# A change to a kernel

A Trainium2 kernel in raw Bass. Each change is traced through the code before it is run; then its result is given, and at the end why.

## The inputs

From the reference program:

~~~python
kernel_name = 'mk_adaln_d1_jaxref_r8_a5ae19'
~~~

The reference program's inputs, by name, type and shape:

~~~text
L0_attn_x: float32 [2, 1024, 128]
L0_attn_in_proj_f: float32 [512, 128]
L0_attn_conv_w_f: float32 [256, 4]
L0_attn_conv_b_f: float32 [256]
L0_attn_x_proj_f: float32 [96, 256]
L0_attn_dt_w_f: float32 [256, 64]
L0_attn_dt_b_f: float32 [256]
L0_attn_A_log_f: float32 [256, 16]
L0_attn_D_f: float32 [256]
L0_attn_out_proj_f: float32 [128, 256]
L0_attn_in_proj_b: float32 [512, 128]
L0_attn_conv_w_b: float32 [256, 4]
L0_attn_conv_b_b: float32 [256]
L0_attn_x_proj_b: float32 [96, 256]
L0_attn_dt_w_b: float32 [256, 64]
L0_attn_dt_b_b: float32 [256]
L0_attn_A_log_b: float32 [256, 16]
L0_attn_D_b: float32 [256]
L0_attn_out_proj_b: float32 [128, 256]
L0_attn_ln_w: float32 [128]
L0_attn_ln_b: float32 [128]
L0_ffn_Wg: float32 [8, 128]
L0_ffn_W1: float32 [8, 128, 512]
L0_ffn_b1: float32 [8, 512]
L0_ffn_W2: float32 [8, 512, 128]
L0_ffn_b2: float32 [8, 128]
L0_c: float32 [2, 128]
L0_wmod: float32 [128, 768]
~~~

## The kernel

This version passes the check below. Parts that the changes do not touch are left out, as marked.

~~~python
import numpy as np
import concourse.bass as bass
from concourse import mybir
from contextlib import ExitStack
NB, L, D = 2, 1024, 128
DI, DS, DC, DR = 256, 16, 4, 64
E, TOPK, F = 8, 64, 512
P = 128
NH = DI // P
NBLK = L // P
CH = 512
NCH = L // CH
BPC = CH // P
XD = DR + 2 * DS
NU = 2 * NB
NG = NU * DS
NT = NG * NH
PAD = DC - 1
FC = F // P
NPAIR = E // 2
EPS = 1e-5
NBIAS = 2 * NH
WPARTS = [("a_log", 2 * NH * DS), ("dskip", 2 * NH),
          ("in_x", 2 * DI), ("in_z", 2 * DI), ("xproj", 2 * NH * XD), ("outproj", 2 * NH * D),
          ("wg", E), ("b1", E * FC), ("b2", E), ("bias", 2 * NBIAS), ("convc", 2 * NH * DC)]
WAT, WCOLS = {}, 0
# ... lines 27 to 29 left out
CONVW_COLS = 2 * DC * DI
FIRST_ITEMS = ([("B", 0), ("B", 1), ("BT", 0)]
               + [("DT", j) for j in range(4)] + [("DV", 0), ("DV", 1), ("DU", 2), ("DU", 3)])
LAST_ITEMS = [("YT", j) for j in range(4)] + [("O", j) for j in range(2)]
NORM_ITEMS = [("LT", 0), ("LT", 1), ("LG", 0), ("ST", 0), ("QT", 0), ("QE", 0), ("CT", 0), ("PS", 0)]
NORM_AT = {8: 0, 9: 1, 11: 2, 12: 3, 13: 4, 14: 5, 15: 6, 30: 7}
POW_AT = (9, 15)
NORM_ITEM_AT = {("LT", 0): 0, ("LT", 1): 1, ("LG", 0): 3, ("ST", 0): 7, ("QT", 0): 15, ("QE", 0): 16, ("CT", 0): 24,
                ("PS", 0): 26}
SOFTMAX_AT = 6
QUARTERS_AT, EXPERTS_AT, CUT_AT = 9, 18, 23
NQ = 4
QL = L // NQ
NR = TOPK // 8
NPICK = 2 * NR - 1
def parts_of(kind):
    return 4 if kind == "X" else 1 if kind in ("QT", "QE", "CT") else 2
def schedule():
    parts = [[] for _ in range(NT)]
    for u in range(NU):
        items = []
        if u + 1 < NU:
            items += [("X", 0, u + 1)]
            items += [(k, j, u - 1) for k, j in LAST_ITEMS] if u > 0 else [("Z", j, u) for j in range(4)]
            items += [("X", j, u + 1) for j in range(1, 4)]
            items += [("B", 0, u + 1), ("B", 1, u + 1), ("BT", 0, u + 1)]
            items += [("DT", j, u + 1) for j in range(4)] + [("Z", j, u + 1) for j in range(4)]
            items += [("DU", j, u + 1) for j in range(4)]
        at = NH * DS * u
        for it in items:
            for p in range(0, parts_of(it[0]), 2):
                parts[at] += [(it, p), (it, p + 1)]
                at += 1
        assert at <= NH * DS * (u + 1) - 2
    at = NH * DS * (NU - 1)
    for (k, j), t in NORM_ITEM_AT.items():
        parts[at + t] += [((k, j, 0), p) for p in range(parts_of(k))]
    for k, j in LAST_ITEMS:
        t = min(t for t in range(3, NH * DS) if not parts[at + t])
        parts[at + t] += [((k, j, NU - 2), 0), ((k, j, NU - 2), 1)]
    ends = [[it for it, p in row if p == parts_of(it[0]) - 1] for row in parts]
    return parts, [row[0] if row else None for row in ends]
PARTS, ENDS = schedule()
SP_AT = 22
GATES_AT, ADD_LN_AT = 9, (11, 13)
ORDER = [(k, j, 0) for k, j in FIRST_ITEMS]
ORDER += [it for it in ENDS if it is not None]
NLAST = len(ORDER)
ORDER += [(k, j, NU - 1) for k, j in LAST_ITEMS] + [(k, j, 1) for k, j in NORM_ITEMS]
NUMBER = {it: n for n, it in enumerate(ORDER)}
NFIRST = len(FIRST_ITEMS)
BY_ACT = ("B", "DT", "DU", "YT", "LT")
BY_DVE = ("DV", "X", "Z", "BT", "O", "LG", "ST", "QT", "QE", "CT", "PS")
def count_of(it, kinds):
    return sum(o[0] in kinds for o in ORDER[:NUMBER[it] + 1])
def product_at(e):
    u, t = divmod(e, DS * NH)
    if u + 1 == NU or t not in (SP_AT + 1, SP_AT + 2):
        return None
    return t - SP_AT - 1
def build_block(nc, x_d, mod_d, wpack_d, bcast_d, dtw_d, w1_d, w2_d, crow_d, out_d):
    fp32 = mybir.dt.float32
    ALU = mybir.AluOpType
    ACT = mybir.ActivationFunctionType
    AX = mybir.AxisListType
    ctx = ExitStack()
    with ctx:
        def sb(name, shape):
            return ctx.enter_context(nc.sbuf_tensor(name, shape, fp32))
        def pb(name, shape):
            return ctx.enter_context(nc.psum_tensor(name, shape, fp32))
        def sem(name):
            return ctx.enter_context(nc.semaphore(name))
# ... lines 103 to 106 left out
        bias3 = ctx.enter_context(nc.sbuf_tensor("bias3", [3, 2, NH, P], mybir.dt.bfloat16))
        ones3 = ctx.enter_context(nc.sbuf_tensor("ones3", [3, 1], mybir.dt.bfloat16))
        part16 = ctx.enter_context(nc.sbuf_tensor("part16", [P, 2, NBIAS], mybir.dt.bfloat16))
# ... lines 110 to 115 left out
        area2 = sb("area2", [P, 2, 2, NBLK, DI])
        duT = [area2[:, p, 0] for p in range(2)]
        gz = [area2[:, p, 1] for p in range(2)]
        bT = sb("bT", [P, 2, NBLK, DS])
        pre = sb("pre", [P, NH, L])
        xdbl = sb("xdbl", [XD, L])
        th = sb("th", [P, CH])
        dA = sb("dA", [P, 3, L])
        dBuT = sb("dBuT", [P, 2, NBLK, DI])
        hc = sb("hc", [P, 3, L])
        area3 = sb("area3", [P, 6 + NH, L])
        hs = area3[:, 0:3, :]
        Cb = area3[:, 3:6, :]
        yg = area3[:, 6:6 + NH, :]
        du = yg
        wtap = sb("wtap", [P, 2, DC, DI])
        Aneg = sb("Aneg", [P, 2, NH, DS])
        dskip = sb("dskip", [P, 2, NH, P])
        ident = sb("ident", [P, P])
        ones = sb("ones", [1, P])
        scT = sb("scT", [P, 4, NB])
        modT = sb("modT", [P, 6, NB])
        g0 = sb("g0", [P, NB, D])
        g1 = sb("g1", [P, NB, D])
        b2g = sb("b2g", [P, NB, E])
        st = sb("st", [P, NB * NBLK, 6])
        mv = sb("mv", [P, NB * NBLK, 2])
        rstd = sb("rstd", [P, NB * NBLK])
        mhalf = sb("mhalf", [P, NB * NBLK])
        upto = ctx.enter_context(nc.sbuf_tensor("upto", [P, P], mybir.dt.bfloat16))
        ones16 = ctx.enter_context(nc.sbuf_tensor("ones16", [P, P], mybir.dt.bfloat16))
        marks = ctx.enter_context(nc.sbuf_tensor("marks", [P, NBLK, 2, E], mybir.dt.bfloat16))
# ... lines 148 to 150 left out
        def bank(it):
            n = NUMBER[it]
            if n >= NLAST:
                return [pro, dBu[1]][(n - NLAST) % 2]
            if n < NFIRST:
                return [pro, yT[:, 0, 0:BPC], yT[:, 0, BPC:NBLK], yT[:, 1, 0:BPC], yT[:, 1, BPC:NBLK]][n % 5]
            return pro
        def flat(b):
            return b[:, :] if len(b.shape) == 2 else b.rearrange("p n t -> p (n t)")
        def wait_x(eng, half, c, u):
            if u == 0:
                eng.wait_ge(x0_ready, half + 1)
            else:
                wait_item(eng, "X", half * NCH + c, u)
# ... lines 165 to 192 left out
        bias_ready = sem("bias_ready")
        gab_kept = sem("gab_kept")
        pro_ready = sem("pro_ready")
        item_act = sem("item_act")
        item_dve = sem("item_dve")
        tanh_ready = sem("tanh_ready")
        delta_ready = sem("delta_ready")
        du_ready = sem("du_ready")
        c_stored = sem("c_stored")
        cb_ready = [sem(f"cb_ready{i}") for i in range(3)]
        da_ready = sem("da_ready")
        dbut_ready = sem("dbut_ready")
        dbu_ready = sem("dbu_ready")
        scan_done = sem("scan_done")
        hc_done = sem("hc_done")
        last_hc = sem("last_hc_done")
        yacc_done = sem("yacc_done")
        gate_done = sem("gate_done")
        act_step = sem("act_step")
        dve_step = sem("dve_step")
        var_ready = sem("var_ready")
        rstd_ready = sem("rstd_ready")
        lnx_ready = sem("lnx_ready")
        exp_ready = sem("exp_ready")
        sm_ready = sem("sm_ready")
# ... lines 218 to 231 left out
        gelu_ready = sem("gelu_ready")
        turned = sem("onehot_turned")
        kept_act = sem("onehot_kept_act")
        kept_dve = sem("onehot_kept_dve")
# ... lines 236 to 241 left out
        s_out = sem("out_stored")
        def w(name, n=None):
            return wp[:, WAT[name]:WAT[name] + (dict(WPARTS)[name] if n is None else n)]
        def down_bank(q):
            return dBu[0] if q % 2 == 0 else dBu[2]
        def up_bank(q):
            return flat(yT[:, 0, q % 2 * BPC:(q % 2 + 1) * BPC])
        def dtb(dr, half):
            at = WAT["bias"] + NBIAS + dr * NH + half
            return wp[:, at:at + 1]
        def unit(u):
            return u // 2, u % 2, u % 2
        def wait_item(eng, *it):
            if it[0] in BY_ACT:
                eng.wait_ge(item_act, count_of(it, BY_ACT))
            else:
                eng.wait_ge(item_dve, count_of(it, BY_DVE))
        def chunks(u):
            return range(NCH) if u % 2 == 0 else range(NCH - 1, -1, -1)
        def wait_delta(eng, half, u):
            if u == 0:
                wait_item(eng, "DT", half * NCH + NCH - 1, 0)
            else:
                eng.wait_ge(delta_ready, NH * (u - 1) + half + 1)
        def xh(half):
            return yT[:, half].rearrange("p n t -> p (n t)")
# ... lines 268 to 322 left out
        def _(sp):
            def load_x(b):
                sp.dma_start(x[:, b], x_d[b].rearrange("(n p) d -> p n d", p=P)).then_inc(s_x[b], 16)
# ... lines 326 to 333 left out
            for g in range(NG):
# ... lines 335 to 341 left out
                if g == NG - DS // 2:
                    wait_item(sp, "X", 3, NU - 1)
                    sp.wait_ge(var_ready, 2)
                    wait_item(sp, "LG", 0, 0)
                    for dst, lo, hi in ((w2a, 0, 4), (w2b, 4, 6), (w2c, 6, 8)):
                        sp.dma_start(dst, w2_d[lo:hi].rearrange("e (c p) h -> p e c h", p=P)).then_inc(s_w2, 16)
                sp.dma_start(Cb[:, g % 3, :], crow_d[u, s:s + 1, :].partition_broadcast(P)).then_inc(cb_ready[g % 3], 16)
            sp.wait_ge(dbu_ready, NCH * NT)
            sp.dma_start(w1s, w1_d.rearrange("e h f -> h e f")).then_inc(s_w1, 16)
            for b in range(NB):
# ... lines 352 to 380 left out
            def pool_du(half, u):
                _, _, par = unit(u)
                wait_delta(g_, half, u)
                for c in range(NCH):
                    wait_item(g_, "X", half * NCH + c, u)
                g_.tensor_tensor(du[:, half, :], delta[par][:, half, :], xc[par][:, half, :],
                                 ALU.mult).then_inc(du_ready, 1)
            pows = [0]
            def rstd_pow(b):
                pows[0] += 1
                g_.wait_ge(var_ready, pows[0])
                rs = slice(b * NBLK, (b + 1) * NBLK)
                g_.tensor_tensor(rstd[:, rs], rstd[:, rs], mhalf[:, rs], ALU.pow).then_inc(rstd_ready, 1)
# ... lines 394 to 414 left out
        def _(act):
            cnt = [0]
            def then_wait(ins):
                cnt[0] += 1
                ins.then_inc(act_step, 1)
                act.wait_ge(act_step, cnt[0])
# ... lines 421 to 427 left out
            def modulate(b):
                act.wait_ge(xn_turned, b + 1)
                for c in range(NCH):
                    src = yT[:, 0, c * BPC:(c + 1) * BPC].rearrange("p n t -> p (n t)") if b == 0 else dBu[1 + c][:, :]
                    last = nc.scalar.activation(hT[:, b, PAD + c * CH:PAD + (c + 1) * CH], src, ACT.Identity,
                                                bias=modT[:, 0, b:b + 1], scale=modT[:, 1, b:b + 1])
                last.then_inc(ht_ready, 1)
            modulate(0)
            def item_a(kind, j, u):
                b, dr, par = unit(u)
                it = (kind, j, u)
                src = flat(bank(it))
                half, c = divmod(j, NCH)
                if kind not in ("DV", "BT", "O", "LG", "ST", "QT", "QE", "CT", "PS"):
                    act.wait_ge(pro_ready, NUMBER[it] + 1)
                if kind in ("X", "Z"):
                    nc.scalar.activation(th[:, :], src, ACT.Tanh).then_inc(tanh_ready, 1)
                elif kind == "B":
                    if u > 0:
                        act.wait_ge(c_stored, 16 * u)
                    nc.scalar.activation(xdbl[:, j * CH:(j + 1) * CH], src[0:XD, :], ACT.Copy).then_inc(item_act, 1)
                elif kind == "DT":
                    dst, func = (delta[par], ACT.Softplus) if u == 0 else (pre, ACT.Identity)
                    nc.scalar.activation(dst[:, half, c * CH:(c + 1) * CH], src, func,
                                         bias=dtb(dr, half)).then_inc(item_act, 1)
                elif kind == "DU":
                    nc.scalar.activation(duT[par][:, c * BPC:(c + 1) * BPC, half * P:(half + 1) * P],
                                         src.rearrange("p (n d) -> p n d", n=BPC), ACT.Copy).then_inc(item_act, 1)
                elif kind == "LT":
                    nc.scalar.activation(lnT[:, u, j * CH:(j + 1) * CH], src, ACT.Identity, bias=modT[:, 3, u:u + 1],
                                         scale=modT[:, 4, u:u + 1]).then_inc(item_act, 1)
                elif kind == "YT":
                    nc.scalar.activation(yg[:, half, c * CH:(c + 1) * CH], src, ACT.Copy).then_inc(item_act, 1)
            def softplus(u):
                _, _, par = unit(u)
                wait_item(act, "DT", NH * NCH - 1, u)
                for half in range(NH):
                    nc.scalar.activation(delta[par][:, half, :], pre[:, half, :], ACT.Softplus).then_inc(delta_ready, 1)
            def exp_tile(e):
                u, s, half = e // (DS * NH), e // NH % DS, e % NH
                _, dr, par = unit(u)
                if s == 0:
                    wait_delta(act, half, u)
                if e >= 3:
                    act.wait_ge(scan_done, NCH * (e - 2))
                nc.scalar.activation(dA[:, e % 3, :], delta[par][:, half, :], ACT.Exp,
                                     scale=Aneg[:, dr, half, s:s + 1]).then_inc(da_ready, 1)
            def scale_block(g, n):
                u, s = divmod(g, DS)
                _, _, par = unit(u)
                return nc.scalar.activation(dBuT[:, g % 2, n, :], duT[par][:, n, :], ACT.Copy,
                                            scale=bT[:, par, n, s:s + 1])
            def scale_blocks(g, i):
                u = g // DS
                c = chunks(u)[i]
                if g % DS == 0 and i == 0:
                    wait_item(act, "DU", 3, u)
                    if u == 0:
                        wait_item(act, "DV", 1, 0)
                    wait_item(act, "BT", 0, u)
                if g >= 2:
                    freed = list(chunks((g - 2) // DS)).index(c)
                    act.wait_ge(dbu_ready, NCH * (NH * (g - 1) - 1) + freed + 1)
                for n in range(c * BPC, (c + 1) * BPC):
                    last = scale_block(g, n)
                last.then_inc(dbut_ready, 1)
            def logits_exp(b):
                wait_item(act, "LG", 0, b)
                rs = slice(b * NBLK, (b + 1) * NBLK)
                nc.scalar.activation(lg[:, rs, :], lg[:, rs, :], ACT.Exp).then_inc(exp_ready, 1)
# ... lines 498 to 507 left out
                act.wait_ge(taps_ready, half + 1)
                nc.scalar.activation(th0[half], xc[0][:, half, :], ACT.Tanh).then_inc(th0_ready, 1)
            nc.scalar.preload_act_table(ACT.Softplus)
            for k, j in FIRST_ITEMS:
                if (k, j) == ("DU", 2):
                    act.wait_ge(others_ready, 1)
                    exp_tile(0)
                item_a(k, j, 0)
            scale_blocks(0, 0)
            scale_blocks(1, 0)
            for e in range(NT):
                g, half = divmod(e, NH)
                if e + 1 < NT:
                    exp_tile(e + 1)
                first = g + 1 < NG and (g + 1) % DS == 0
                if half == 0:
                    if g + 1 < NG:
                        scale_blocks(g + 1, 0 if first else 1)
                else:
                    if first:
                        scale_blocks(g + 1, 1)
                    if g + 2 < NG and (g + 2) % DS != 0:
                        scale_blocks(g + 2, 0)
                if e and ENDS[e - 1] is not None:
                    item_a(*ENDS[e - 1])
                if e % (DS * NH) == SP_AT and g // DS + 1 < NU:
                    softplus(g // DS + 1)
                if e == NH * DS * (NU - 1) + SOFTMAX_AT - 1:
                    logits_exp(0)
            for k, j in LAST_ITEMS:
                item_a(k, j, NU - 1)
            def gathered_tokens(b):
                act.wait_ge(gathered, b + 1)
                nc.scalar.activation(exT[:, b, :], dBu[0][:, :], ACT.Identity,
                                     bias=modT[:, 3, b:b + 1], scale=modT[:, 4, b:b + 1]).then_inc(ext_ready, 1)
            def slots_softmax(b):
                act.wait_ge(slots_shifted, b + 1)
                nc.scalar.activation(slg[:, b], slg[:, b], ACT.Exp).then_inc(slots_exp, 1)
            def keep_turned(b, m):
                q, c = divmod(m, NCH)
                act.wait_ge(turned, b * 2 * NPAIR + m + 1)
                nc.scalar.activation(onehotT[:, b, q, c * BPC:(c + 1) * BPC, :], yT[:, 1, c * BPC:(c + 1) * BPC],
                                     ACT.Copy).then_inc(kept_act, 1)
            def keep_down(b, q):
                act.wait_ge(down_ready, b * NPAIR + q + 1)
                for e in (2 * q, 2 * q + 1):
                    last = nc.scalar.activation(eoT[:, e, :], down_bank(q)[:, e % 2 * TOPK:(e % 2 + 1) * TOPK], ACT.Identity,
                                                bias=b2g[:, b, e:e + 1], scale=modT[:, 5, b:b + 1])
                last.then_inc(eot_ready, 1)
            def hidden(b, q):
                act.wait_ge(up_ready, b * NPAIR + q + 1)
                if q >= 2:
                    act.wait_ge(down_ready, b * NPAIR + q - 1)
                for i in range(2):
                    for c in range(FC):
                        at = (i * FC + c) * TOPK
                        last = nc.scalar.activation(hid[:, q % 2, i, c, :], up_bank(q)[:, at:at + TOPK],
                                                    ACT.Gelu_apprx_tanh, bias=b1c[:, 2 * q + i, c:c + 1])
                last.then_inc(gelu_ready, 1)
            def keep_eo(b, q):
                act.wait_ge(gcol_ready, 1)
                act.wait_ge(eo_turned, b * NPAIR + q + 1)
                nc.scalar.activation(eo[:, b, q, :], down_bank(q)[:, P:2 * P], ACT.Copy,
                                     scale=gcol[:, b, q:q + 1]).then_inc(eo_ready, 1)
# ... lines 572 to 603 left out
        def _(dve):
            cnt = [0]
            def step(ins):
                cnt[0] += 1
                ins.then_inc(dve_step, 1)
                dve.wait_ge(dve_step, cnt[0])
            def x_stats(b):
                rows = range(b * NBLK, (b + 1) * NBLK)
                rs = slice(b * NBLK, (b + 1) * NBLK)
                dve.wait_ge(s_x[b], 16)
                for n in rows:
                    last = nc.vector.bn_stats(st[:, n, :], x[:, b, n % NBLK, :])
                step(last)
                for n in rows:
                    last = nc.vector.bn_aggr(mv[:, n, :], st[:, n, :])
                step(last)
                nc.vector.tensor_scalar(rstd[:, rs], mv[:, rs, 1], EPS, None, ALU.add).then_inc(xvar_ready, 1)
            def x_norm(b):
                dve.wait_ge(xrstd_ready, b + 1)
                for n in range(NBLK):
                    r = b * NBLK + n
                    last = nc.vector.tensor_scalar(acc[:, b, n, :], x[:, b, n, :], mv[:, r, 0:1], rstd[:, r:r + 1],
                                                   ALU.subtract, ALU.mult)
                last.then_inc(xn_ready, 1)
# ... lines 628 to 641 left out
            nc.vector.tensor_scalar(modT[:, 1, :], modT[:, 1, :], 1.0, None, ALU.add)
            nc.vector.tensor_scalar(modT[:, 4, :], modT[:, 4, :], 1.0, None, ALU.add).then_inc(modt_ready, 1)
            nc.vector.tensor_copy(part16[:, 0, :], biasc).then_inc(scaled_ready, 1)
            def first_taps(half):
                dve.wait_ge(acc0_ready, half + 1)
                for k in range(DC - 2, -1, -1):
                    back = DC - 1 - k
                    ins = nc.vector.scalar_tensor_tensor(xc[0][:, half, back:L], xh(half)[:, 0:L - back],
                                                         convc[:, 0, half, k:k + 1], xc[0][:, half, back:L],
                                                         ALU.mult, ALU.add)
                    if k:
                        step(ins)
                    else:
                        ins.then_inc(taps_ready, 1)
            def first_x(half):
                dve.wait_ge(th0_ready, half + 1)
                nc.vector.scalar_tensor_tensor(xc[0][:, half, :], th0[half], 1.0, xc[0][:, half, :],
                                               ALU.add, ALU.mult).then_inc(x0_ready, 1)
            def first_du(half):
                wait_delta(dve, half, 0)
                nc.vector.tensor_tensor(du[:, half, :], delta[0][:, half, :], xc[0][:, half, :],
                                        ALU.mult).then_inc(du_ready, 1)
            def bias_parts():
                dve.wait_ge(scaled_ready, 1)
                step(nc.vector.tensor_copy(part32[:, :, 0], part16[:, 0, :]))
                step(nc.vector.tensor_tensor(part32[:, :, 2], biasc, part32[:, :, 0], ALU.subtract))
                step(nc.vector.tensor_copy(part16[:, 1, :], part32[:, :, 2]))
                step(nc.vector.tensor_copy(part32[:, :, 1], part16[:, 1, :]))
                nc.vector.tensor_tensor(part32[:, :, 2], part32[:, :, 2], part32[:, :, 1],
                                        ALU.subtract).then_inc(parts_ready, 1)
            def keep_gate_rows():
                dve.wait_ge(gab_ready, 1)
                nc.vector.tensor_copy(gtemp[:, 0, :], dBu[0][:, 0:NB * D]).then_inc(gab_kept, 1)
            def first_high_blocks():
                wait_item(dve, "BT", 0, 0)
                wait_item(dve, "DV", 1, 0)
                wait_item(dve, "DU", 3, 0)
                for n in range(NBLK // 2, NBLK):
                    last = nc.vector.tensor_scalar(dBuT[:, 0, n, :], duT[0][:, n, :], bT[:, 0, n, 0:1], None, ALU.mult)
                last.then_inc(high0_ready, 1)
            def tap_weights():
                dve.wait_ge(s_cw, 16)
                for dr in range(2):
                    for k in range(DC):
                        last = nc.vector.scalar_tensor_tensor(wtap[:, dr, k, :], convw[:, dr, k, :], 0.5, inx[:, dr, :],
                                                              ALU.mult, ALU.mult)
                last.then_inc(weights_ready, 1)
            def other_weights():
                nc.vector.tensor_scalar(wz, wz, 0.5, None, ALU.mult)
                dve.wait_ge(aexp_ready, 1)
                nc.vector.tensor_scalar(Aneg[:, :, :, :], Aneg[:, :, :, :], -1.0, None, ALU.mult)
                dve.wait_ge(s_c, 10)
                for dr in range(2):
                    for half in range(NH):
                        at = WAT["dskip"] + dr * NH + half
                        last = nc.vector.tensor_scalar(dskip[:, dr, half, :], ident[:, :], wp[:, at:at + 1], None, ALU.mult)
                last.then_inc(others_ready, 1)
            def clamp_gate(out, g, sign, size):
                step(nc.vector.tensor_scalar(sign, g, 0.0, 2.0, ALU.is_ge, ALU.mult))
                step(nc.vector.scalar_tensor_tensor(size, g, -1.0, g, ALU.mult, ALU.max))
                step(nc.vector.tensor_scalar(size, size, 0.25, None, ALU.max))
                step(nc.vector.scalar_tensor_tensor(out, sign, -1.0, size, ALU.add, ALU.mult))
            def gates():
                dve.wait_ge(gab_kept, 1)
                clamp_gate(gtemp[:, 0, :], gtemp[:, 0, :], gtemp[:, 1, :], gtemp[:, 2, :])
                dve.wait_ge(s_v, 32)
                for b in range(NB):
                    ga = gtemp[:, 0, b * D:(b + 1) * D]
                    nc.vector.tensor_tensor(g1[:, b, :], ga, lnw, ALU.mult)
                    step(nc.vector.tensor_tensor(g0[:, b, :], ga, lnb, ALU.mult))
                clamp_gate(modT[:, 5, :], modT[:, 5, :], scT[:, 0, :], scT[:, 1, :])
                for b in range(NB):
                    nc.vector.tensor_scalar(b2g[:, b, :], w("b2"), modT[:, 5, b:b + 1], None, ALU.mult)
            def add_ln_b(b):
                step(nc.vector.tensor_tensor(x[:, b], x[:, b], g0[:, b:b + 1, :].to_broadcast([P, NBLK, D]), ALU.add))
            def item_v(kind, j, u):
# ... lines 718 to 729 left out
                elif kind == "DV":
                    dve.wait_ge(pro_ready, NUMBER[it] + 1)
                    nc.vector.tensor_copy(duT[par][:, c * BPC:(c + 1) * BPC, half * P:(half + 1) * P],
                                          src.rearrange("p (n d) -> p n d", n=BPC)).then_inc(item_dve, 1)
                elif kind == "BT":
                    dve.wait_ge(pro_ready, NUMBER[it] + 1)
# ... lines 736 to 752 left out
                elif kind == "QE":
# ... lines 754 to 757 left out
                    nc.vector.tensor_tensor(fold.rearrange("p (q k) -> p q k", q=2), lists[:, 0:2, :], others,
                                            ALU.max).then_inc(item_dve, 1)
                    wait_item(dve, *it)
                elif kind == "CT":
# ... lines 762 to 777 left out
                elif kind == "O":
                    dst = acc[:, b, j * BPC:(j + 1) * BPC, :].rearrange("p n d -> p (n d)")
                    dve.wait_ge(pro_ready, NUMBER[it] + 1)
                    if dr == 0:
# ... lines 782 to 784 left out
            def norm_stage(b, stage):
# ... lines 786 to 790 left out
                if stage in (0, 5):
                    for n in rows:
                        last = nc.vector.bn_stats(st[:, n, :], src[:, b, n % NBLK, :])
                    step(last)
                elif stage in (1, 6):
                    for n in rows:
                        last = nc.vector.bn_aggr(mv[:, n, :], st[:, n, :])
                    step(last)
                    nc.vector.tensor_scalar(rstd[:, rs], mv[:, rs, 1], EPS, None, ALU.add).then_inc(var_ready, 1)
                elif stage in (2, 7):
                    dve.wait_ge(rstd_ready, 2 * b + (1 if stage == 2 else 2))
                    if stage == 7 and b == 0:
                        dve.wait_ge(delta_ready, NH * (NU - 1))
                    dst = acc if stage == 2 else lnx
                    for r in rows:
                        last = nc.vector.tensor_scalar(dst[:, b, r % NBLK, :], src[:, b, r % NBLK, :], mv[:, r, 0:1],
                                                       rstd[:, r:r + 1], ALU.subtract, ALU.mult)
                    if stage == 2:
                        step(last)
                    else:
                        last.then_inc(lnx_ready, 1)
                elif stage == 3:
                    step(nc.vector.tensor_tensor(acc[:, b], acc[:, b], g1[:, b:b + 1, :].to_broadcast([P, NBLK, D]),
                                                 ALU.mult))
                elif stage == 4:
                    step(nc.vector.tensor_tensor(x[:, b], x[:, b], acc[:, b], ALU.add))
            def scan_chunk(e, i):
                u, q = e // (DS * NH), NCH * e + i
                c = chunks(u)[i]
                if i == 0:
                    dve.wait_ge(da_ready, e + 1)
                    if e >= 3:
                        dve.wait_ge(hc_done, e - 2)
                dve.wait_ge(dbu_ready, q + 1)
                if i:
                    dve.wait_ge(scan_done, q)
                lo, hi = c * CH, (c + 1) * CH
                if u % 2 == 0:
                    init = hs[:, e % 3, lo - 1:lo] if i else 0.0
                    nc.vector.tensor_tensor_scan(hs[:, e % 3, lo:hi], dA[:, e % 3, lo:hi], dBu[q % 3][:, :],
                                                 init, ALU.mult, ALU.add).then_inc(scan_done, 1)
                else:
                    init = hs[:, e % 3, hi:hi + 1] if i else 0.0
                    nc.vector.tensor_tensor_scan(hs[:, e % 3, lo:hi][:, ::-1], dA[:, e % 3, lo:hi][:, ::-1],
                                                 dBu[q % 3][:, ::-1], init, ALU.mult, ALU.add).then_inc(scan_done, 1)
            def gate(u, half):
                _, _, par = unit(u)
                dve.wait_ge(yacc_done, NH * DS * (u + 1) - (NH - 1 - half))
                wait_item(dve, "Z", 3, u)
                at = gz[par][:, :, half * P:(half + 1) * P]
                nc.vector.tensor_tensor(at, yT[:, half], at, ALU.mult).then_inc(gate_done, 1)
            def softmax(b):
                rs = slice(b * NBLK, (b + 1) * NBLK)
                dve.wait_ge(exp_ready, b + 1)
                step(nc.vector.tensor_reduce(lsum[:, rs], lg[:, rs, :], AX.X, ALU.add))
                step(nc.vector.reciprocal(lsum[:, rs], lsum[:, rs]))
                nc.vector.tensor_tensor(sm[:, b], lg[:, rs, :], lsum[:, rs].unsqueeze(2).to_broadcast([P, NBLK, E]),
                                        ALU.mult).then_inc(sm_ready, 1)
            def pick_quarters(b, k):
                r, marking = divmod(k, 2)
                src = smT if r == 0 else smW
                row = best4[:, 8 * r:8 * r + 8]
                if marking:
                    step(nc.vector.match_replace(smW, row, src, -1.0))
                elif k == NPICK - 1:
                    nc.vector.max(row, src).then_inc(quarters_ready, 1)
                else:
                    step(nc.vector.max(row, src))
            def pick_experts(b, k):
                r, marking = divmod(k, 2)
                src = fold if r == 0 else foldW
                row = best[:, 8 * r:8 * r + 8]
                if marking:
                    step(nc.vector.match_replace(foldW, row, src, -1.0))
                else:
                    step(nc.vector.max(row, src))
            def cut_rows(b):
                last = best[:, TOPK - 1:TOPK]
                nc.vector.tensor_copy(spread[:, 0, :], last.to_broadcast([E, P])).then_inc(cut_ready, 1)
                step(nc.vector.tensor_scalar(same, best, last, None, ALU.is_equal))
                step(nc.vector.tensor_reduce(room, same, AX.X, ALU.add))
                nc.vector.tensor_copy(spread[:, 1, :], room.to_broadcast([E, P])).then_inc(room_ready, 1)
            def build_onehot(b, ns):
                wait_item(dve, "PS", 0, b)
                for n in ns:
                    nc.vector.tensor_tensor(onehot[:, b, n, :].rearrange("p (e k) -> p e k", e=E),
                                            posT[:, b, n, :].unsqueeze(2).to_broadcast([P, E, TOPK]),
                                            iotak[:, :].unsqueeze(1).to_broadcast([P, E, TOPK]),
                                            ALU.is_equal).then_inc(onehot_ready, 1)
            def slots_shift(b):
                slogits = dBu[0][:, 0:NPAIR * E].rearrange("p (q e) -> p q e", e=E)
                dve.wait_ge(slogits_ready, b + 1)
                step(nc.vector.tensor_reduce(smax[:, b], slogits, AX.X, ALU.max))
                nc.vector.tensor_tensor(slg[:, b], slogits, smax[:, b].unsqueeze(2).to_broadcast([P, NPAIR, E]),
                                        ALU.subtract).then_inc(slots_shifted, 1)
            def slots_weights(b):
                dve.wait_ge(slots_exp, b + 1)
                step(nc.vector.tensor_reduce(smax[:, b], slg[:, b], AX.X, ALU.add))
                step(nc.vector.reciprocal(smax[:, b], smax[:, b]))
                step(nc.vector.tensor_tensor(gtmp[:, b], slg[:, b], emask[:, :, :], ALU.mult))
                step(nc.vector.tensor_reduce(gcol[:, b], gtmp[:, b], AX.X, ALU.add))
                ins = nc.vector.tensor_tensor(gcol[:, b], gcol[:, b], smax[:, b], ALU.mult)
                if b == 0:
                    ins.then_inc(gcol_ready, 1)
                else:
                    step(ins)
            def add_experts(b):
                for c in range(NCH):
                    dve.wait_ge(scattered, NCH * b + c + 1)
                    ns = slice(c * BPC, (c + 1) * BPC)
                    nc.vector.tensor_tensor(x[:, b, ns, :], yT[:, 0, ns, :], x[:, b, ns, :], ALU.add).then_inc(x2_ready, 1)
            bias_parts()
# ... lines 903 to 911 left out
            tap_weights()
            item_v("BT", 0, 0)
            for half in range(NH):
                first_du(half)
            item_v("DV", 0, 0)
            item_v("DV", 1, 0)
            first_high_blocks()
            for e in range(NT):
                g, half = divmod(e, NH)
                u, s = divmod(g, DS)
                scan_chunk(e, 0)
                if u > 0 and e % (NH * DS) in (1, 2):
                    gate(u - 1, e % (NH * DS) - 1)
                if e and ENDS[e - 1] is not None:
                    item_v(*ENDS[e - 1])
                scan_chunk(e, 1)
                if e == GATES_AT:
                    gates()
                if e in ADD_LN_AT:
                    add_ln_b(ADD_LN_AT.index(e))
                if e - NH * DS * (NU - 2) in NORM_AT:
                    norm_stage(0, NORM_AT[e - NH * DS * (NU - 2)])
                if u == NU - 1:
                    t = e % (NH * DS)
                    if t == SOFTMAX_AT:
                        softmax(0)
                    elif QUARTERS_AT <= t < QUARTERS_AT + NPICK // 3:
                        for k in range(3 * (t - QUARTERS_AT), 3 * (t - QUARTERS_AT) + 3):
                            pick_quarters(0, k)
# ... lines 941 to 945 left out
            def last_product():
                e = NT - 1
                dve.wait_ge(cb_ready[(NG - 1) % 3], 16 * ((NG - 1) // 3 + 1))
                dve.wait_ge(yacc_done, e - 2)
                dve.wait_ge(scan_done, NCH * NT)
                nc.vector.tensor_tensor(hc[:, e % 3, :], hs[:, e % 3, :], Cb[:, (NG - 1) % 3, :],
                                        ALU.mult).then_inc(last_hc, 1)
            def shifted_norm(b):
                rows = range(b * NBLK, (b + 1) * NBLK)
                for r in rows:
                    last = nc.vector.scalar_tensor_tensor(acc[:, b, r % NBLK, :], acc[:, b, r % NBLK, :], mv[:, r, 0:1],
                                                          g1[:, b, :], ALU.subtract, ALU.mult)
                step(last)
            def add_norm(b):
                rows = range(b * NBLK, (b + 1) * NBLK)
                dve.wait_ge(rstd_ready, 2 * b + 1)
                for r in rows:
                    last = nc.vector.scalar_tensor_tensor(x[:, b, r % NBLK, :], acc[:, b, r % NBLK, :], rstd[:, r:r + 1],
                                                          x[:, b, r % NBLK, :], ALU.mult, ALU.add)
                step(last)
# ... lines 966 to 996 left out
            def keep_down(b, q):
                dve.wait_ge(down_ready, b * NPAIR + q + 1)
                for e in (2 * q, 2 * q + 1):
                    last = nc.vector.tensor_scalar(eoT[:, e, :], down_bank(q)[:, e % 2 * TOPK:(e % 2 + 1) * TOPK], modT[:, 5, b:b + 1],
                                                   b2g[:, b, e:e + 1], ALU.mult, ALU.add)
                last.then_inc(eot_ready, 1)
            def keep_eo(b, q):
                dve.wait_ge(eo_turned, b * NPAIR + q + 1)
                nc.vector.tensor_scalar(eo[:, b, q, :], down_bank(q)[:, P:2 * P], gcol[:, b, q:q + 1], None,
                                        ALU.mult).then_inc(eo_ready, 1)
            for q in range(NPAIR):
                dve.wait_ge(turned, 2 * NPAIR + 2 * q + 2)
                nc.vector.tensor_copy(onehotT[:, 1, q, BPC:NBLK, :], yT[:, 1, BPC:NBLK]).then_inc(kept_dve, 1)
                if q:
                    keep_down(1, q - 1)
# ... lines 1012 to 1018 left out
        def _(pe):
            def mm(out, lhsT, rhs, start, stop):
                return nc.tensor.matmul(out, lhsT, rhs, start=start, stop=stop, skip_group_check=True)
            def turn(out, in_, start, idn=None):
                return nc.tensor.matmul(out, in_, ident[:, :] if idn is None else idn, start=start, stop=True,
                                        is_transpose=True, skip_group_check=True)
# ... lines 1025 to 1029 left out
            def turn_xn(b):
                pe.wait_ge(xn_ready, b + 1)
                for n in range(NBLK):
                    dst = yT[:, 0, n, :] if b == 0 else dBu[1 + n // BPC][:, n % BPC * P:(n % BPC + 1) * P]
                    last = turn(dst, acc[:, b, n, :], True)
                last.then_inc(xn_turned, 1)
# ... lines 1036 to 1046 left out
            def turn_parts():
                pe.wait_ge(parts_ready, 1)
                pe.wait_ge(modt_ready, 1)
                for k in range(NBIAS):
                    last = turn(pro[0:3, k * P:(k + 1) * P], part32[:, k, :], True)
                last.then_inc(parts_turned, 1)
            def item_t(it, part):
# ... lines 1054 to 1139 left out
                elif kind == "O":
                    if part == 0:
                        wait_item(pe, "YT", 3, u)
                    for i in (2 * part, 2 * part + 1):
                        n = j * BPC + i
                        o = dst[:, i * D:(i + 1) * D]
                        if dr == 0:
                            turn(o, hT[:, b, PAD + n * P:PAD + (n + 1) * P], True)
                        for h in range(NH):
                            last = mm(o, yg[:, h, n * P:(n + 1) * P], outproj[:, dr, h, :],
                                      dr == 1 and h == 0, h == NH - 1)
                if part == parts_of(kind) - 1:
                    last.then_inc(pro_ready, 1)
            def dbu_chunk(e, i):
                u, half = e // (DS * NH), e % NH
                g, q = e // NH, NCH * e + i
                c = chunks(u)[i]
                if e == 0 and i == 1:
                    pe.wait_ge(high0_ready, 1)
                elif half == 0:
                    pe.wait_ge(dbut_ready, max(NCH * g - 1, 0) + i + 1)
                if q >= 3:
                    pe.wait_ge(scan_done, q - 2)
                for k in range(BPC):
                    last = turn(dBu[q % 3][:, k * P:(k + 1) * P],
                                dBuT[:, g % 2, c * BPC + k, half * P:(half + 1) * P], True)
                last.then_inc(dbu_ready, 1)
            def y_start(u, half):
                _, dr, par = unit(u)
                if u > 0:
                    pe.wait_ge(gate_done, NH * (u - 1) + half + 1)
                for n in range(NBLK):
                    mm(yT[:, half, n, :], xc[par][:, half, n * P:(n + 1) * P], dskip[:, dr, half, :],
                       n % BPC == 0, True)
            def y_add(e):
                half = e % NH
                if e == NT - 1:
                    pe.wait_ge(last_hc, 1)
                else:
                    pe.wait_ge(hc_done, e + 1)
                for n in range(NBLK):
                    last = turn(yT[:, half, n, :], hc[:, e % 3, n * P:(n + 1) * P], False)
                last.then_inc(yacc_done, 1)
# ... lines 1183 to 1188 left out
            for k, j in FIRST_ITEMS[NCH:]:
                if (k, j) == ("DT", 0):
                    pe.wait_ge(s_v, 32)
                for part in range(parts_of(k)):
# ... lines 1193 to 1210 left out
            def gather(b, ns):
                for n in ns:
                    pe.wait_ge(onehot_ready, b * NBLK + n + 1)
                    last = mm(dBu[0][:, :], lnx[:, b, n, :], onehot[:, b, n, :], n == 0, n == NBLK - 1)
                if n == NBLK - 1:
                    last.then_inc(gathered, 1)
            def slot_logits(b):
                pe.wait_ge(ext_ready, b + 1)
                for q in range(NPAIR):
                    last = mm(dBu[0][:, q * E:(q + 1) * E], exT[:, b, q * P:(q + 1) * P], w("wg"), True, True)
                last.then_inc(slogits_ready, 1)
            def up(b, q):
                if q >= 2:
                    pe.wait_ge(gelu_ready, b * NPAIR + q - 1)
                for i in range(2):
                    for c in range(FC):
                        at = (i * FC + c) * TOPK
                        e = 2 * q + i
                        last = mm(up_bank(q)[:, at:at + TOPK], w1s[:, e, c * P:(c + 1) * P],
                                  exT[:, b, e * TOPK:(e + 1) * TOPK], True, True)
                last.then_inc(up_ready, 1)
            def down(b, q):
                pe.wait_ge(gelu_ready, b * NPAIR + q + 1)
                if q == 0:
                    pe.wait_ge(slots_shifted, b + 1)
                if q >= 2:
                    pe.wait_ge(eo_ready, b * NPAIR + q - 1)
                for i in range(2):
                    e = 2 * q + i
                    for c in range(FC):
                        last = mm(down_bank(q)[:, e % 2 * TOPK:(e % 2 + 1) * TOPK], w2s[e][:, c, :], hid[:, q % 2, i, c, :],
                                  c == 0, c == FC - 1)
                last.then_inc(down_ready, 1)
            def turn_onehot(b, m):
                q, c = divmod(m, NCH)
                if b == 0 and m >= 2:
                    pe.wait_ge(kept_act, m - 1)
                elif b == 1 and m < 2:
                    pe.wait_ge(kept_act, 2 * NPAIR)
                elif b == 1:
                    pe.wait_ge(kept_dve if c else kept_act, (0 if c else 2 * NPAIR) + m // 2)
                for n in range(c * BPC, (c + 1) * BPC):
                    last = turn(yT[:, 1, n, :], onehot[:, b, n, q * P:(q + 1) * P], True)
                last.then_inc(turned, 1)
            def turn_eo(b, q):
                pe.wait_ge(eot_ready, b * NPAIR + q + 1)
                last = turn(down_bank(q)[:, P:2 * P], eoT[:, 2 * q:2 * q + 2, :].rearrange("p e k -> p (e k)"), True)
                last.then_inc(eo_turned, 1)
            def experts(b):
                pe.wait_ge(x2_ready, 2)
                for q in range(NPAIR):
                    up(b, q)
                    turn_onehot(b, 2 * q)
                    turn_onehot(b, 2 * q + 1)
                    if q:
                        down(b, q - 1)
                    if q >= 2:
                        turn_eo(b, q - 2)
            def norm_items(items):
                for k, j in items:
                    for part in range(parts_of(k)):
                        item_t((k, j, 1), part)
# ... lines 1273 to 1334 left out
def kernel(**inputs):
# ... lines 1336 to 1338 left out
    def both(name, lay):
        return [lay(a[f"L0_attn_{name}_{d}"]) for d in "fb"]
    def halves(m):
        return m.reshape(NH, P, -1).transpose(1, 0, 2).reshape(P, -1)
# ... lines 1343 to 1355 left out
    aps = [nc.dram_tensor(k, v.shape, mybir.dt.from_np(v.dtype), kind="ExternalInput").ap() for k, v in arrays.items()]
    crow = nc.dram_tensor("c_rows", (NU, DS, L), mybir.dt.float32, kind="Internal").ap()
    out = nc.dram_tensor("out", (NB, L, D), mybir.dt.float32, kind="ExternalOutput").ap()
# ... lines 1359 to 1362 left out
~~~

## The check

Each version is built for the chip and then run in the instruction-level simulator with its race detector on. The run must end, and the outputs must be finite and agree with the reference within bounds. A version can fail by a data race, a semaphore race, a deadlock, NaN or inf, wrong values, a read of memory that it has not written, or a refusal by the build. The simulator fills memory that was never written with NaN and refuses most reads of bytes that still belong to an earlier tile.

## Change 1, to the kernel above

~~~diff
--- before.py
+++ after.py
@@ -45,22 +45,34 @@
 def parts_of(kind):
     return 4 if kind == "X" else 1 if kind in ("QT", "QE", "CT") else 2
 def schedule():
-    parts = [[] for _ in range(NT)]
+    parts, softplus_at = [[] for _ in range(NT)], [0] * (NU - 1)
     for u in range(NU):
         items = []
         if u + 1 < NU:
-            items += [("X", 0, u + 1)]
-            items += [(k, j, u - 1) for k, j in LAST_ITEMS] if u > 0 else [("Z", j, u) for j in range(4)]
-            items += [("X", j, u + 1) for j in range(1, 4)]
-            items += [("B", 0, u + 1), ("B", 1, u + 1), ("BT", 0, u + 1)]
-            items += [("DT", j, u + 1) for j in range(4)] + [("Z", j, u + 1) for j in range(4)]
-            items += [("DU", j, u + 1) for j in range(4)]
+            turned = [(k, j, u - 1) for k, j in LAST_ITEMS[0:4]]
+            added = [(k, j, u - 1) for k, j in LAST_ITEMS[4:6]]
+            early = [("X", 0, u + 1)]
+            z = [("Z", j, u + 1) for j in range(4)]
+            x = [("X", j, u + 1) for j in range(1, 4)]
+            steps = [("B", 0, u + 1), ("B", 1, u + 1), ("BT", 0, u + 1)] + [("DT", j, u + 1) for j in range(4)]
+            turns = [("DU", j, u + 1) for j in range(4)]
+            if u == 0:
+                items = early + [("Z", j, 0) for j in range(4)] + x + steps + [None, None] + z + turns
+            elif u + 2 < NU:
+                items = early + turned + x + steps + added + z + turns
+            else:
+                items = early + turned + added + z[0:2] + x + steps + [None, None] + turns + z[2:4]
         at = NH * DS * u
         for it in items:
+            if it is None:
+                at += 1
+                continue
+            if it[0] == "DT":
+                softplus_at[u] = at - NH * DS * u + 1
             for p in range(0, parts_of(it[0]), 2):
                 parts[at] += [(it, p), (it, p + 1)]
                 at += 1
-        assert at <= NH * DS * (u + 1) - 2
+        assert at <= NH * DS * (u + 1) - 1
     at = NH * DS * (NU - 1)
     for (k, j), t in NORM_ITEM_AT.items():
         parts[at + t] += [((k, j, 0), p) for p in range(parts_of(k))]
@@ -68,9 +80,12 @@
         t = min(t for t in range(3, NH * DS) if not parts[at + t])
         parts[at + t] += [((k, j, NU - 2), 0), ((k, j, NU - 2), 1)]
     ends = [[it for it, p in row if p == parts_of(it[0]) - 1] for row in parts]
-    return parts, [row[0] if row else None for row in ends]
-PARTS, ENDS = schedule()
-SP_AT = 22
+    return parts, [row[0] if row else None for row in ends], softplus_at
+PARTS, ENDS, SP_AT = schedule()
+BY_VECTOR = []
+for _u in range(NU - 1):
+    for _e in range(NH * DS * _u + SP_AT[_u], NH * DS * _u + SP_AT[_u] + 3):
+        BY_VECTOR.append((_e // NH + 2, 0) if _e % NH else (_e // NH + 1, 1))
 GATES_AT, ADD_LN_AT = 9, (11, 13)
 ORDER = [(k, j, 0) for k, j in FIRST_ITEMS]
 ORDER += [it for it in ENDS if it is not None]
@@ -82,11 +97,13 @@
 BY_DVE = ("DV", "X", "Z", "BT", "O", "LG", "ST", "QT", "QE", "CT", "PS")
 def count_of(it, kinds):
     return sum(o[0] in kinds for o in ORDER[:NUMBER[it] + 1])
+def by_scalar(g, i):
+    return NCH * g + i + 1 - sum(c <= (g, i) for c in [(0, 1)] + BY_VECTOR)
 def product_at(e):
     u, t = divmod(e, DS * NH)
-    if u + 1 == NU or t not in (SP_AT + 1, SP_AT + 2):
+    if u + 1 == NU or t - SP_AT[u] not in (1, 2):
         return None
-    return t - SP_AT - 1
+    return t - SP_AT[u] - 1
 def build_block(nc, x_d, mod_d, wpack_d, bcast_d, dtw_d, w1_d, w2_d, crow_d, out_d):
     fp32 = mybir.dt.float32
     ALU = mybir.AluOpType
@@ -202,6 +219,7 @@
         cb_ready = [sem(f"cb_ready{i}") for i in range(3)]
         da_ready = sem("da_ready")
         dbut_ready = sem("dbut_ready")
+        vector_scaled = sem("blocks_scaled_by_vector")
         dbu_ready = sem("dbu_ready")
         scan_done = sem("scan_done")
         hc_done = sem("hc_done")
@@ -517,21 +535,25 @@
             scale_blocks(1, 0)
             for e in range(NT):
                 g, half = divmod(e, NH)
-                if e + 1 < NT:
+                u, t = divmod(e, DS * NH)
+                ahead = u + 1 < NU and t == SP_AT[u]
+                if e + 1 < NT and not (u + 1 < NU and t == SP_AT[u] + 1):
                     exp_tile(e + 1)
+                if ahead:
+                    exp_tile(e + 2)
                 first = g + 1 < NG and (g + 1) % DS == 0
                 if half == 0:
-                    if g + 1 < NG:
+                    if g + 1 < NG and (g + 1, 1) not in BY_VECTOR:
                         scale_blocks(g + 1, 0 if first else 1)
                 else:
                     if first:
                         scale_blocks(g + 1, 1)
-                    if g + 2 < NG and (g + 2) % DS != 0:
+                    if g + 2 < NG and (g + 2) % DS != 0 and (g + 2, 0) not in BY_VECTOR:
                         scale_blocks(g + 2, 0)
                 if e and ENDS[e - 1] is not None:
                     item_a(*ENDS[e - 1])
-                if e % (DS * NH) == SP_AT and g // DS + 1 < NU:
-                    softplus(g // DS + 1)
+                if ahead:
+                    softplus(u + 1)
                 if e == NH * DS * (NU - 1) + SOFTMAX_AT - 1:
                     logits_exp(0)
             for k, j in LAST_ITEMS:
@@ -679,6 +701,16 @@
                 for n in range(NBLK // 2, NBLK):
                     last = nc.vector.tensor_scalar(dBuT[:, 0, n, :], duT[0][:, n, :], bT[:, 0, n, 0:1], None, ALU.mult)
                 last.then_inc(high0_ready, 1)
+            def scale_four(g, i):
+                u, s = divmod(g, DS)
+                _, _, par = unit(u)
+                c = chunks(u)[i]
+                freed = list(chunks((g - 2) // DS)).index(c)
+                dve.wait_ge(dbu_ready, NCH * (NH * (g - 1) - 1) + freed + 1)
+                for n in range(c * BPC, (c + 1) * BPC):
+                    last = nc.vector.tensor_scalar(dBuT[:, g % 2, n, :], duT[par][:, n, :], bT[:, par, n, s:s + 1],
+                                                   None, ALU.mult)
+                last.then_inc(vector_scaled, 1)
             def tap_weights():
                 dve.wait_ge(s_cw, 16)
                 for dr in range(2):
@@ -925,6 +957,8 @@
                 if e and ENDS[e - 1] is not None:
                     item_v(*ENDS[e - 1])
                 scan_chunk(e, 1)
+                if u + 1 < NU and 0 <= e % (DS * NH) - SP_AT[u] < 3:
+                    scale_four(*BY_VECTOR[3 * u + e % (DS * NH) - SP_AT[u]])
                 if e == GATES_AT:
                     gates()
                 if e in ADD_LN_AT:
@@ -1157,7 +1191,10 @@
                 if e == 0 and i == 1:
                     pe.wait_ge(high0_ready, 1)
                 elif half == 0:
-                    pe.wait_ge(dbut_ready, max(NCH * g - 1, 0) + i + 1)
+                    if (g, i) in BY_VECTOR:
+                        pe.wait_ge(vector_scaled, BY_VECTOR.index((g, i)) + 1)
+                    else:
+                        pe.wait_ge(dbut_ready, by_scalar(g, i))
                 if q >= 3:
                     pe.wait_ge(scan_done, q - 2)
                 for k in range(BPC):
~~~

### Trace

1. The diff, in order.
 - `schedule()` reorders the items of units 1 and 2, adds `None` holes, records `softplus_at`, and relaxes the assert to `- 1`.
 - `SP_AT` becomes a list, and `BY_VECTOR` names three (g, i) chunks per unit.
 - `by_scalar` is a new count, and `product_at` uses `SP_AT[u]`.
 - There is a new semaphore `vector_scaled`.
 - The Scalar loop issues one `exp_tile` early, skips the BY_VECTOR chunks and moves `softplus`.
 - `scale_four` is new on Vector, writing `dBuT` from `duT` and `bT`, and is called after `scan_chunk(e, 1)`.
 - `dbu_chunk` waits on `vector_scaled` or on the new count.

2. Slots, relative to each unit of 32.
 - u=0: X0 0-1, Z(0) 2-5, X1-3 6-11, B 12-13, BT 14, DT 15-18, holes 19-20, Z(1) 21-24, DU 25-28.
 - u=1: X0 0-1, YT(0) 2-5, X 6-11, B/BT 12-14, DT 15-18, O(0) 19-20, Z(2) 21-24, DU 25-28.
 - u=2: X0 0-1, YT(1) 2-5, O(1) 6-7, Z0-1 8-9, X1-3 10-15, B 16-17, BT 18, DT 19-22, holes 23-24, DU 25-28, Z2-3 29-30.
 - The last `at` is 29, 29 and 31, so the assert holds. `SP_AT` = [19, 19, 23].

3. Does the Scalar queue block on DU at a unit's start? `scale_blocks(16, 0)` is issued at e=30 and waits for DU 3. DU 3 sits in slot 28, so `item_a` handles it at e=29, ahead on the same queue. Units 1 and 2 match. No block arises there.

4. BY_VECTOR. For u=0, e=19, 20, 21 give (11,0), (11,1), (12,0). For u=1, e=51..53 give (27,0), (27,1), (28,0). For u=2, e=87..89 give (45,0), (45,1), (46,0). Scalar at e=19 (g=9, half 1) would do (11,0), at e=20 (11,1), at e=21 (12,0); all three are skipped. Each chunk has exactly one producer.

5. Counts. `by_scalar(0,0)` = 1, (1,0) = 3-1 = 2, (1,1) = 3; the old formula gives 1, 2, 3. After the first three vector chunks, (12,1) = 24+1+1-4 = 22. Scalar's count at that point is the 26 chunks through (12,1) less (0,1) and three, which is 22. `BY_VECTOR.index + 1` follows the order of the calls. The counts agree.

6. Does `scale_four` overwrite blocks that TensorE still reads? (11,0) waits `dbu_ready` >= 2*19+1 = 39, the read of g=9, half 1, chunk 0. (11,1) waits 40, and (12,0) waits 2*21+1 = 43. In unit 1 the index maps through `chunks` the same way. The next Scalar write of that `dBuT` slot waits on a later `dbu_ready`, which TensorE raises after its `vector_scaled` wait. The operands are fp32 SBUF with a [P,1] scalar, legal on Vector. The Scalar write of `duT` reaches Vector through `dbut_ready`, TensorE and `dbu_ready`.

7. Can the early exponential deadlock or overwrite? At e=19 `exp_tile(21)` waits `scan_done` >= 2*19 = 38, the scans through e=18. Those do not depend on any later Scalar instruction. e=20 then skips `exp_tile(21)`, so `da_ready` counts stay in order. At u=2 the same holds with 89. TensorE needs (11,0) for q=44, after scan_done 42 (e=20), and Vector supplies it at e=19. No cycle appears.

8. Moved Z. Z(3) writes `gz[1]`, which YT(1) reads. YT(1) occupies slots 2-5 and Z slots 8-9, 29-30, and `pro_ready` counts put the YT reads first. The internals of item_t and item_v are partly left out.

9. Moved O. In u=1, O(0) now comes after DT(2). It reads `yg[:, h, n * P:(n + 1) * P]` for both h. The kernel states `du = yg`. Who writes `du` next? `pool_du(half, 2)`, which waits `wait_delta(g_, half, u)` and the X items of its half. X0..X3 end in slots up to 11. `softplus(2)` is issued at e=32+19=51 after `wait_item(act, "DT", 3, 2)`, slot 50. None of these waits covers O(0) in slots 51 and 52.

10. Was that covered before the change? The old unit 1 had O(0) in slots 6-7 ahead of DT(2). TensorE matmuls complete in program order by the Trainium skill's tensor-engine page, so the DT increment of `pro_ready`, then `item_act`, then `delta_ready`, covered O's reads of `yg`. In u=2, O(1) still precedes DT. Only u=1 lost the link.

11. Does the position in the Pool queue close it? `product_at` gives half 0 at t=20 (e=52) and half 1 at t=21 (e=53); the call site is left out. Suppose `pool_du(0, 2)` follows the product of e=52, which needs both scans of e=52. Vector issues `item_v` for ENDS[51] = O0 before `scan_chunk(52, 1)`, so O0's matmuls are finished.
 O1 is ENDS[52], which Vector takes only at e=53, between its two scan chunks. Thus the e=52 scans carry no wait for O1. They carry `dbu_ready` for q=105, which does not name O1's item. A `yacc_done` wait of the kind e-2 covers TensorE only through `y_add(49)`.

12. Bytes: O1 (j=1) reads `yg[:, 0, 512:1024]` and `yg[:, 1, 512:1024]` for n=4..7. `pool_du(0, 2)` writes `du[:, 0, :]`, columns 0..1023, the same bytes on another engine. If the call came before the product, O0 could be exposed as well. `pool_du(1, 2)` after e=53 is covered by O1's item. So the exposed pair is the half-0 write against O1's reads, with no printed wait between them.

13. Remaining: O(0) writes `acc` before O(1) at unit 2, and `norm_stage(0, 0)` at t=8 still follows O1(1) of slot 7. DU(3) in slot 25 needs Pool's product slot t=24, which does not depend on it. Both close.

14. Weighing: the new Vector blocks, counts and early exponentials close. The displaced O(0) loses its ordering against Pool's overwrite of the aliased `yg`. Values may even come out right by timing, but the race detector is expected to report TensorE's read against Pool's write. The unseen Pool and TensorE loops are the uncertainty. The forecast is a data race in unit 1.

Verdict before the run: it fails with a data race (chance of passing: 17 in 100).

### Result

The version failed with a data race.

~~~text
RaceCondition: Single-core race (core 0)
WRITE(area3) without proper synchronization with prior op READ(area3) which is PE instruction #1046, but this WRITE is only synchronized with PE instructions through #1036.
Prior Instruction I-4963 :  PE Matmult out=[dt.float32@pro_set:[[512, 128], [1, 128]]] in=[dt.float32@wp_set+1476:[[2060, 128], [1, 128]], dt.float32@area3_set+6144:[[8192, 128], [1, 128]]] start_tensor_calc=False stop_tensor_calc=False tile_size=(128, 128) tile_position=(0, 0) 
Current Instruction I-458 :  PL TensorTensor wait:S[item_dve]>=18 out=[dt.float32@area3_set+6144:[[8192, 128], [1, 1024]]] in=[dt.float32@area1_set+2048:[[8192, 128], [1, 1024]], dt.float32@area1_set:[[8192, 128], [1, 1024]]] op=AluOpType.mult  update:S[du_ready]++1
~~~

## Trying a fix

Steps 9 and 12 found it. The write at `area3_set+6144` waiting for `item_dve` 18 (X 1 of unit 2) is `pool_du(0, 2)`; PE #1046 reads `yg[:, 0, 0:128]` for O 0, beyond the covered #1036. Waiting for O 1 covers both items.

~~~diff
--- before.py
+++ after.py
@@ -400,4 +400,6 @@
                 _, _, par = unit(u)
                 wait_delta(g_, half, u)
+                if u >= 2:
+                    wait_item(g_, "O", 1, u - 2)
                 for c in range(NCH):
                     wait_item(g_, "X", half * NCH + c, u)
~~~

The count of O 1 rises only after Vector has seen its `pro_ready`, so every read of `yg` by both O items precedes the write. The risk is a cycle: Vector takes O 1 at e=53, before which it needs products only through e=50. TensorE likely adds no later product than e=51 ahead of O 1, so a deadlock is unlikely. In unit 3 the wait names an item of slot 7. A hidden second race remains possible. Chance of passing: 82 in 100.

The patched version passed the check.

The run confirms that waiting for O 1 closes the reported race without a deadlock; the patched version was not run on a chip. It cures the fault: Pool's write now follows the reads of `yg` by both items. Pool gives up overlapping these products with the O matmuls. In unit 3 the wait adds no new order. The forecast's place for TensorE's products rested on left-out lines. The try's "Steps 9 and 12 found it" credits step 12 too much: of that step only the alternative, in which O 0 is exposed as well, covers the reported pair.

## Why change 1 failed

Before change 1, O(0) stood ahead of the DT items, and in-order matmul completion let `delta_ready` vouch for the reads of `yg`. Behind DT, with `du = yg` kept, Pool's write needs a wait that covers them. The deciding rule is in the Trainium skill's architecture overview: engines run independently, and unsynchronised access to the same memory is a real hazard. A chip could feed overwritten values to the projection.

The trace in hindsight. The forecast of a data race was right. Steps 9 and 10 decided it.

Step 12 is false in "So the exposed pair is the half-0 write against O1's reads": the message names columns 0 to 127 of half 0, which are read by O 0 at n=0.

Step 11 rested on a guess, "Suppose `pool_du(0, 2)` follows the product of e=52", with the Pool loop left out. Step 12's alternative, "If the call came before the product, O0 could be exposed as well", fits the message, though the call itself remains unseen. Step 11's "so O0's matmuls are finished" does not hold for the write: the message shows that Pool had no order after a matmul of O 0. Step 12's "`pool_du(1, 2)` after e=53 is covered by O1's item" rests on the same guess. Whether O 1 also raced was not shown by a run; the patched version orders both items and both halves.

To carry over. When a schedule change moves a reader of an aliased buffer past the item whose completion released the next writer, list that writer's waits and check that one still follows the moved reader.
